# A change to a kernel

A Trainium2 kernel in raw Bass. Each change is traced through the code before it is run; then its result is given, and at the end why.

## The inputs

From the reference program:

~~~python
kernel_name = 'mk_perceiver_d2_seqx_r2_ca94e5'
~~~

The reference program's inputs, by name, type and shape:

~~~text
x: float32 [16, 64, 512]
ctx_1024: float32 [16, 512, 512]
mask_S2_ik0: int32 [512]
L0_xattn_qkv_w: float32 [1536, 512]
L0_xattn_proj_w: float32 [512, 512]
L0_xattn_proj_b: float32 [512]
L0_attn_Wq: float32 [512, 512]
L0_attn_bq: float32 [512]
L0_attn_Wk: float32 [512, 512]
L0_attn_bk: float32 [512]
L0_attn_Wv: float32 [512, 512]
L0_attn_bv: float32 [512]
L0_attn_Wp: float32 [32, 32]
L0_ffn_k0: bool [1024, 2048]
L0_ffn_k1: bool [2048, 2048]
L0_ffn_k2: bool [2048, 512]
L0_ffn_s0: float32 []
L0_ffn_s1: float32 []
L0_ffn_s2: float32 []
L1_xattn_Wq: float32 [512, 512]
L1_xattn_bq: float32 [512]
L1_xattn_Wk: float32 [512, 512]
L1_xattn_bk: float32 [512]
L1_xattn_Wv: float32 [512, 512]
L1_xattn_bv: float32 [512]
L1_attn_Wq: float32 [512, 1024]
L1_attn_bq: float32 [1024]
L1_attn_Wk: float32 [512, 1024]
L1_attn_bk: float32 [1024]
L1_attn_Wv: float32 [512, 1024]
L1_attn_bv: float32 [1024]
L1_attn_Wo: float32 [1024, 512]
L1_attn_bo: float32 [512]
L1_ffn_clip_x: float32 [1]
L1_ffn_clip_down: float32 [1]
L1_ffn_w_gate: float32 [1408, 512]
L1_ffn_w_up: float32 [1408, 512]
L1_ffn_w_down: float32 [512, 1408]
~~~

## The kernel

This version passes the check below. Parts that the changes do not touch are left out, as marked.

~~~python
from contextlib import ExitStack
import numpy as np
import concourse.bass as bass
from concourse import mybir
F32 = mybir.dt.float32
F32R = mybir.dt.float32r
F16 = mybir.dt.float16
BF16 = mybir.dt.bfloat16
U8 = mybir.dt.uint8
I32 = mybir.dt.int32
ALU = mybir.AluOpType
ACT = mybir.ActivationFunctionType
AX_X = mybir.AxisListType.X
P = 128
D = 512
KC = D // P
BATCH, SEQ = 16, 64
TOKENS = BATCH * SEQ
TILES = TOKENS // P
# ... lines 20 to 22 left out
QMAX = 127.0
ROUND = 1.5 * 2.0 ** 23
SIGN_SHIFTS = (2.0 ** -4, 2.0 ** -5)
class Core:
# ... lines 27 to 29 left out
    def sbuf(self, stack, name, shape, dtype=F32):
        return stack.enter_context(self.nc.sbuf_tensor(name, shape, dtype))
    def psum(self, stack, name, shape, dtype=F32):
        return stack.enter_context(self.nc.psum_tensor(name, shape, dtype))
    def sem(self, stack, name):
        s = self.nc.alloc_semaphore(name)
        self.sems.append(s)
        return s
# ... lines 38 to 57 left out
        sem = lambda n: core.sem(stack, f"{tag}_{n}")
        self.core, self.io, self.scale = core, io, scale
# ... lines 60 to 133 left out
def cross_attention(core, block, tag, front, qw_sb, kw_sb, m_hi, m_lo, ctx_rows, ctx_cols, qw, kw, vw, out_bias, scale, mask=None, proj=None,
                    biases=None, clip=None, x=None, identity=None, following=None, spare_weights=None, context=None, outputs=None, freed=None, successor=None):
    nc = core.nc
    xres, ident = core.xres, core.ident
# ... lines 138 to 140 left out
    with ExitStack() as st:
        sb = lambda n, s, d=F32: core.sbuf(st, f"{tag}_{n}", s, d)
        sem = lambda n: core.sem(st, f"{tag}_{n}")
# ... lines 144 to 189 left out
        bank = core.bank
        S_BANK = ET_BANK = AT_BANK = [0, 1]
# ... lines 192 to 433 left out
        def _(act):
# ... lines 435 to 439 left out
            def copy_queries(n, half):
# ... lines 441 to 443 left out
                else:
                    for a in range(2):
                        c = 2 * half + a
                        ins = act.activation(qT[:, c, :], bank[Q_BANK[half]][:, a * PT:(a + 1) * PT], ACT.Identity,
                                             bias=u_col[:, c:c + 1], scale=scale)
# ... lines 449 to 517 left out
        def _(dve):
# ... lines 519 to 530 left out
            def split_x(n):
                for s in range(2):
                    dve.wait_ge(xhi_ok, 2 * n + s + 1)
                    at = slice(s * P, (s + 1) * P)
# ... lines 535 to 648 left out
        def _(pool):
# ... lines 650 to 654 left out
            if biases is not None:
                pool.wait_ge(small_in, 16 * n_small)
                pool.memset(ones[:, :], 1.0).then_inc(prep, 1)
                for n, (mix, weights, by) in enumerate(((q_mix, qw_sb, bk_sb), (k_mix, kw_sb, bq_sb))):
                    for k in range(KC):
# ... lines 660 to 662 left out
                        part = term if k else mix
# ... lines 664 to 697 left out
class Rounding:
    def __init__(self, core, stack, io):
        nc = core.nc
        I = io["f1_wg"].shape[0]
        IC = I // P
        self.I, self.IC = I, IC
        counts = (IC, IC, KC)
        firsts = (0, IC, 2 * IC)
        maxima, steps, inverses = (core.sbuf(stack, f"f1_w_{n}", [P, sum(counts)]) for n in ("max", "step", "inv"))
# ... lines 707 to 719 left out
        for rows, cols, kept in ((io["f1_wg"], io["f1_wgT"], self.gate), (io["f1_wu"], io["f1_wuT"], self.up)):
# ... lines 721 to 734 left out
def head_attention(core, block, tag, heads, front, weights, x_done, sign_weights, sign_inputs, sign_scales):
    nc = core.nc
    xres, ident = core.xres, core.ident
    HD = D // heads
    PT = 2 * P
    PAIRS = heads // 2
    TURNS = TILES // 2
    FIRST = TURNS
    with ExitStack() as st:
        sb = lambda n, s, d=F32: core.sbuf(st, f"{tag}_{n}", s, d)
        sem = lambda n: core.sem(st, f"{tag}_{n}")
# ... lines 746 to 763 left out
        bank = core.bank
        K_BANK = [4, 5]
        Q_BANK = [0, 1]
        S_BANK = [[0, 1], [2, 3]]
# ... lines 768 to 812 left out
        def _(pe):
# ... lines 814 to 840 left out
            def scores(s, n):
                for g in (2 * n, 2 * n + 1):
                    cols = slice((g % 2) * 4 * SEQ, (g % 2 + 1) * 4 * SEQ)
# ... lines 844 to 902 left out
        def _(act):
# ... lines 904 to 908 left out
            def exponentials(i, s, n):
                act.wait_ge(max_ok, 4 * i + 2 * s + n + 1)
                for j in range(8):
                    h = 8 * n + j
                    ins = act.activation(e_sb[s][n][:, j * SEQ:(j + 1) * SEQ], bank[S_BANK[s][n]][:, j * SEQ:(j + 1) * SEQ], ACT.Exp,
                                         bias=nmax[s][:, h:h + 1], accum_out=total[s][:, h:h + 1])
# ... lines 915 to 917 left out
            def turn(i, first, last):
# ... lines 919 to 925 left out
                for g in range(2):
                    act.wait_ge(q_done, 2 * i + g + 1)
                    for a in range(2):
                        c = 2 * g + a
                        ins = act.activation(qT[:, c, :], bank[Q_BANK[g]][:, a * PT:(a + 1) * PT], ACT.Identity,
                                             bias=bq_col[:, c:c + 1])
# ... lines 932 to 955 left out
        def _(dve):
# ... lines 957 to 968 left out
            def split_x(n):
                for s in range(2):
                    dve.wait_ge(xhi_ok, 2 * (FIRST + n) + s + 1)
                    at = slice(s * P, (s + 1) * P)
# ... lines 973 to 993 left out
            def sign_scale_steps():
# ... lines 995 to 999 left out
                dve.tensor_scalar(sgn[:, 1:2], sgn[:, 1:2], -1.0, SIGN_SHIFTS[1], ALU.add, ALU.mult).then_inc(sc, 1)
                dve.tensor_tensor(s_abs[:, 0:2], s_abs[:, 0:2], scales_in[:, 0:2], ALU.max).then_inc(sc, 1)
                dve.wait_ge(sc, 5)
                dve.tensor_tensor(s_abs[:, 3:4], s_abs[:, 0:1], s_abs[:, 1:2], ALU.mult).then_inc(sc, 1)
                dve.wait_ge(sc, 6)
                dve.tensor_scalar(out_scale[:, :], s_abs[:, 3:4], scales_in[:, 2:3], 4.0 * 2.0 / (SIGN_SHIFTS[0] * SIGN_SHIFTS[1]),
                                  ALU.mult, ALU.mult).then_inc(sc, 1)
                dve.wait_ge(sc, 7)
            def turn(i, first, last):
# ... lines 1009 to 1020 left out
                dve.tensor_tensor(expanded[:, i, :], upper[:, i, :], lower[:, i, :], ALU.subtract).then_inc(sign_ok, 1)
# ... lines 1022 to 1026 left out
                if not first:
                    for s in range(2):
                        at = bass.ts(2 * i + s - 2, P)
                        dve.wait_ge(fhi_ok, 2 * i + s - 1)
                        dve.tensor_tensor(fT_lo[:, :, at], as_chunks(bank[F_BANK[s]][:, :]), fT_hi[:, :, at],
                                          ALU.subtract).then_inc(flo_ok, 1)
# ... lines 1033 to 1049 left out
                for s in range(2):
                    dve.memset(core.spare[:, 4 + s:5 + s], 0.0)
                    kept = core.stats[:, 2 * i + s, :] if last else fstats[:, s, :]
                    dve.bn_stats(kept, xres[:, 2 * i + s, :]).then_inc(next_stats, 1)
# ... lines 1054 to 1068 left out
        def _(pool):
            def rstd(n):
                pool.wait_ge(var_ok, 2 * (FIRST + n) + 2)
                pool.tensor_tensor(mv[:, :, 2], mv[:, :, 1], core.eps[:, 0:1].to_broadcast([P, 2]), ALU.add).then_inc(rstd_ok, 1)
                pool.wait_ge(rstd_ok, 2 * (FIRST + n) + 1)
                pool.tensor_tensor(mv[:, :, 3], mv[:, :, 2], core.minus_half[:, 0:1].to_broadcast([P, 2]), ALU.pow).then_inc(rstd_ok, 1)
            def normalise_signs(n, again):
                pool.wait_ge(fvar_ok, 2 * n + 2)
                pool.tensor_tensor(fmv[:, :, 2], fmv[:, :, 1], core.eps[:, 0:1].to_broadcast([P, 2]), ALU.add).then_inc(frstd_ok, 1)
                pool.wait_ge(frstd_ok, 2 * n + 1)
                pool.tensor_tensor(fmv[:, :, 3], fmv[:, :, 2], core.minus_half[:, 0:1].to_broadcast([P, 2]), ALU.pow).then_inc(frstd_ok, 1)
                pool.wait_ge(frstd_ok, 2 * n + 2)
                for s in range(2):
                    if again:
                        pool.wait_ge(fT_done, 2 * n + s - 1)
                    pool.tensor_scalar(fn[s][:, :], xres[:, 2 * n + s, :], fmv[:, s, 0:1], fmv[:, s, 3:4],
                                       ALU.subtract, ALU.mult).then_inc(fn_ok, 1)
# ... lines 1086 to 1088 left out
            def turn(i, first, last, again=True):
                if not first:
                    normalise_signs(i - 1, again)
                for s in range(2):
                    pool.wait_ge(xn_ok, 2 * (FIRST + i) + s + 1)
                    pool.tensor_tensor(xres[:, 2 * i + s, :], xres[:, 2 * i + s, :], out_bias[:, :], ALU.add).then_inc(xb_ok, 1)
# ... lines 1095 to 1101 left out
class RotaryFront:
    def __init__(self, core, tag, heads, io, scale):
        F = io["s1_wv"].shape[1]
# ... lines 1105 to 1108 left out
        self.heads, self.F, self.FC, self.NB, self.scale, self.tag = heads, F, FC, NB, scale, tag
# ... lines 1110 to 1148 left out
        sem = lambda n: core.sem(None, f"{tag}_{n}")
# ... lines 1150 to 1166 left out
        cols = lambda t, n: t[:, :, n * D:(n + 1) * D]
# ... lines 1168 to 1188 left out
    def split_lo(self, dve, n):
        _, raw, hi, lo = self.pieces[n]
        dve.wait_ge(self.hi_ok, n + 1)
        dve.tensor_tensor(lo, raw, hi.bitcast(F32), ALU.subtract).then_inc(self.lo_ok, 1)
    def scale_bias(self, dve):
        dve.wait_ge(self.small_in, 16 * self.N_SMALL)
        dve.tensor_scalar(self.bq_col[:, :], self.bq_col[:, :], self.scale, None, ALU.mult).then_inc(self.scaled_ok, 1)
# ... lines 1196 to 1205 left out
    def add_bias(self, pool, xres, row):
        pool.tensor_tensor(xres[:, row, :], xres[:, row, :], self.out_bias[:, :], ALU.add).then_inc(self.xb_ok, 1)
class FfnFront:
    def __init__(self, core, tag, weights, clips):
        self.core, self.weights, self.clips, self.tag = core, weights, clips, tag
        I, IC = weights.I, weights.IC
        HT = TOKENS // 2
        with ExitStack() as early:
            sb = lambda n, s, d=F32: core.sbuf(early, f"{tag}_{n}", s, d)
            self.gT = sb("gT", [P, KC, I], BF16)
            self.uT = sb("uT", [P, KC, I], BF16)
            self.dT = sb("dT", [P, IC, D], BF16)
            self.xT_q = sb("xT_q", [P, KC, TOKENS], BF16)
            self.d_row = sb("d_row", [P, D])
# ... lines 1220 to 1222 left out
            self.plus_round = sb("plus_round", [P, 1])
# ... lines 1224 to 1227 left out
            self.a_max = sb("a_max", [P, 2])
            self.a_all = sb("a_all", [P, 2])
            self.a_step = sb("a_step", [P, 2])
            self.a_inv = sb("a_inv", [P, 2])
            self.h_max = sb("h_max", [P, 2 * IC])
            sb("unused", [P, 1128])
            self.inner = sb("inner", [P, IC, TOKENS])
            self.y32 = [sb(f"y{n}", [P, D]) for n in range(2)]
            self.xT = sb("xT", [P, KC, TOKENS])
            sb("under_stats", [P, 24])
            self.xn = [sb(f"xn{n}", [P, D]) for n in range(6)]
            self.inner_q = sb("inner_q", [P, IC, TOKENS], BF16)
            self.silu = [sb(f"silu{n}", [P, HT]) for n in range(2)]
        self.bank = [core.bank[n] for n in (2, 3, 2, 3, 6, 7, 2, 3)]
    def open_semaphores(self):
        sem = lambda n: self.core.sem(None, f"{self.tag}_{n}")
# ... lines 1244 to 1254 left out
    def load(self, sp):
        sp.dma_start(self.clip_in[:, :], self.clips.partition_broadcast(P)).then_inc(self.clips_in, 16)
        sp.dma_start(self.gT[:, :, :], self.weights.gate).then_inc(self.gate_in, 16)
        sp.dma_start(self.uT[:, :, :], self.weights.up).then_inc(self.up_in, 16)
        sp.dma_start(self.d_row[:, :], self.weights.step_row.partition_broadcast(P)).then_inc(self.row_in, 16)
        sp.dma_start(self.dT[:, :, :], self.weights.down).then_inc(self.down_in, 16)
    def transpose(self, pe, t):
        pe.wait_ge(self.xn_ok, t + 1)
        if t in (2, 3):
            pe.wait_ge(self.xT_ok, t - 1)
        if t in (6, 7):
            pe.wait_ge(self.xT_ok, t - 3)
        for k in range(KC):
            mm = pe.transpose(self.bank[t][:, k * P:(k + 1) * P], self.xn[t % 6][:, k * P:(k + 1) * P], self.core.ident[:, :])
        mm.then_inc(self.xT_done, 1)
    def copy(self, act, t):
        act.wait_ge(self.xT_done, t + 1)
        act.copy(self.xT[:, :, t * P:(t + 1) * P], self.bank[t][:, :].rearrange("p (k n) -> p k n", k=KC)).then_inc(self.xT_ok, 1)
# ... lines 1273 to 1275 left out
    def variances(self, dve, first, last):
# ... lines 1277 to 1280 left out
        dve.tensor_scalar(self.var[:, first:last], self.mv[:, first:last, 1], LN_EPS, None, ALU.add).then_inc(self.var_ok, 1)
# ... lines 1282 to 1285 left out
    def normalise(self, dve, n, t):
# ... lines 1287 to 1289 left out
        dve.tensor_scalar(self.xn[t % 6][:, :], self.core.xres[:, t, :], self.mv[:, t, 0:1], self.rstd[:, t:t + 1],
                          ALU.subtract, ALU.mult).then_inc(self.xn_ok, 1)
        dve.wait_ge(self.xn_ok, t + 1)
        dve.tensor_reduce(self.a_rows[:, t:t + 1], self.xn[t % 6][:, :], AX_X, ALU.max, apply_absolute_value=True).then_inc(self.rowmax_ok, 1)
def rotary_attention(core, block, rot, front, x_done, scale, ffn, finished):
    xres, ident = core.xres, core.ident
    heads, F, NB, FC = rot.heads, rot.F, rot.NB, rot.FC
    HD = F // heads
# ... lines 1298 to 1301 left out
    HB = D // HD
    TURNS = TILES // 2
    AHEAD = TURNS
    with ExitStack() as st:
        sem = lambda n: core.sem(st, f"{rot.tag}_{n}")
# ... lines 1307 to 1315 left out
        bank = core.bank
        S_BANK = [[0, 1], [2, 3]]
# ... lines 1318 to 1355 left out
        ffn.open_semaphores()
# ... lines 1357 to 1361 left out
        def _(pe):
# ... lines 1363 to 1383 left out
            def project_values(s, banks):
                for n in banks:
                    cols = slice(n * D, (n + 1) * D)
# ... lines 1387 to 1391 left out
            def scores(i, s, groups):
                for g in groups:
                    at = bank[S_BANK[s][g // 2]]
                    cols = slice((g % 2) * 4 * SEQ, (g % 2 + 1) * 4 * SEQ)
# ... lines 1396 to 1412 left out
            def attend(i, s):
                pe.wait_ge(att_ok, NB * (2 * i + s + 1))
                pe.wait_ge(v_ok, 2 * i + s + 1)
                for n in range(2):
                    pe.wait_ge(pT_ok, 4 * i + 2 * s + n + 1)
                    for j in range(4):
                        m = 4 * n + j
                        cols = slice(2 * m % HB * HD, (2 * m % HB + 2) * HD)
# ... lines 1421 to 1486 left out
        def _(act):
# ... lines 1488 to 1491 left out
            def turn(i, first, last=False):
                for m, (done, read, col, by) in enumerate(((k_done, k_read, bk_col, 1.0), (q_done, q_read, bq_col, scale))):
                    for g in range(GROUPS):
# ... lines 1495 to 1497 left out
                        for a in range(2):
                            c = g + GROUPS * a
                            ins = act.activation(pair[:, a, :], bank[PROJ_BANK[g]][:, a * PT:(a + 1) * PT], ACT.Identity,
                                                 bias=col[:, c:c + 1], scale=by)
# ... lines 1502 to 1514 left out
                for s in range(2):
                    for n in range(2):
                        act.wait_ge(max_ok, 4 * i + 2 * s + n + 1)
                        for j in range(8):
                            h = 8 * n + j
                            ins = act.activation(e_sb[n][:, j * SEQ:(j + 1) * SEQ], bank[S_BANK[s][n]][:, j * SEQ:(j + 1) * SEQ], ACT.Exp,
                                                 bias=nmax[s][:, h:h + 1], accum_out=total[s][:, h:h + 1])
# ... lines 1522 to 1541 left out
        def _(dve):
            def layernorm(first, n):
                for s in range(2):
                    dve.bn_stats(stats[:, s, :], xres[:, first + s, :]).then_inc(stats_ok, 1)
# ... lines 1546 to 1550 left out
                for s in range(2):
                    dve.tensor_scalar(xn[s][:, :], xres[:, first + s, :], mv[:, s, 0:1], mv[:, s, 3:4],
                                      ALU.subtract, ALU.mult).then_inc(xn_ok, 1)
            def split_x(n):
                for s in range(2):
                    dve.wait_ge(xhi_ok, 2 * n + s + 1)
                    at = slice(s * P, (s + 1) * P)
                    dve.tensor_tensor(xT_lo[:, :, at], as_chunks(bank[X_BANK[s]][:, :]),
                                      xT_hi[:, :, at].bitcast(F32), ALU.subtract).then_inc(xlo_ok, 1)
# ... lines 1560 to 1573 left out
            def negative_maxima(i, s, n):
                dve.wait_ge(s_done, 8 * i + 4 * s + 2 * n + 2)
                dve.tensor_reduce(nmax[s][:, 8 * n:8 * n + 8], bank[S_BANK[s][n]][:, :].rearrange("p (j k) -> p j k", j=8),
                                  AX_X, ALU.max, negate=True).then_inc(max_ok, 1)
            def normalise(i, s):
# ... lines 1579 to 1582 left out
                for n in range(NB):
                    dve.tensor_tensor(att[:, n * D:(n + 1) * D].rearrange("p (h e) -> p h e", e=HD),
                                      bank[AV_BANK[n]][:, :].rearrange("p (h e) -> p h e", e=HD),
                                      total[s][:, HB * n:HB * (n + 1)].rearrange("p (h o) -> p h o", o=1).to_broadcast([P, HB, HD]),
                                      ALU.mult).then_inc(att_ok, 1)
            def split_outputs(i, s):
                for n in range(NB):
                    dve.wait_ge(aT_ok, NB * (2 * i + s) + n + 1)
                    ins = dve.tensor_tensor(aT_lo[:, 4 * n:4 * n + 4, :], as_chunks(bank[AT_BANK[s][n]][:, :]),
                                            aT_hi[:, 4 * n:4 * n + 4, :].bitcast(F32), ALU.subtract)
                ins.then_inc(alo_ok, 1)
            def add_to_x(i, s):
                dve.wait_ge(y_done, 2 * i + s + 1)
                dve.wait_ge(xb_ok, 2 * i + s + 1)
                dve.tensor_tensor(xres[:, 2 * i + s, :], bank[s][:, :], xres[:, 2 * i + s, :], ALU.add).then_inc(x_ok, 1)
            def row_statistics(i, s):
                dve.wait_ge(x_ok, 2 * i + s + 2)
                dve.memset(core.spare[:, 4 + s:5 + s], 0.0)
                dve.bn_stats(core.stats[:, 2 * i + s, :], xres[:, 2 * i + s, :]).then_inc(next_stats, 1)
            def turn(i, first, last=False):
                next_first = (2 * i + 2) % TILES
                table = lambda n: tables[:, n:n + 1, :].to_broadcast([P, 8, SEQ])
                flat = lambda ap: ap.rearrange("p a (t n) -> p (a t) n", n=SEQ)
                def spread_keys(s, g):
                    if 4 * s + g >= 2:
                        dve.wait_ge(s_done, 8 * i + 4 * s + g - 1)
                    for a in range(AB):
                        ins = dve.tensor_tensor(
                            k_diag[g % 2][:, a, :, :].rearrange("p b (j n) -> p b j n", j=4),
                            kT[:, g, a, s * P:(s + 1) * P].rearrange("p (b o n) -> p b o n", o=1, n=SEQ).to_broadcast([P, 2, 4, SEQ]),
                            spread[:, :].rearrange("p (b j o) -> p b j o", b=1, o=1).to_broadcast([P, 2, 4, SEQ]), ALU.mult)
                    ins.then_inc(kd_ok, 1)
                for n in range(2 * GROUPS):
# ... lines 1616 to 1620 left out
                    for t in range(2):
                        ins = dve.tensor_tensor(flat(prods[t]), flat(pair[:, :, :]), table(t), ALU.mult)
# ... lines 1623 to 1636 left out
                if last:
                    dve.memset(ffn.plus_round[:, :], ROUND).then_inc(ffn.set_ok, 1)
                    dve.wait_ge(next_stats, 2 * i)
                    ffn.variances(dve, 0, 2 * i)
# ... lines 1641 to 1643 left out
                if last:
                    ffn.normalise(dve, 0, 0)
                    ffn.normalise(dve, 0, 1)
# ... lines 1647 to 1653 left out
                if last:
                    for t in range(2, 2 * i):
                        ffn.normalise(dve, 0, t)
                add_to_x(i, 0)
                if last:
                    row_statistics(i, 0)
                    dve.wait_ge(next_stats, 2 * i + 1)
                    ffn.variances(dve, 2 * i, 2 * i + 1)
                split_outputs(i, 1)
                if last:
                    ffn.normalise(dve, 1, 2 * i)
# ... lines 1665 to 1672 left out
            ffn.variances(dve, TILES - 1, TILES)
            ffn.normalise(dve, 2, TILES - 1)
        @block.gpsimd
        def _(pool):
            def rstd(n):
                pool.wait_ge(var_ok, 2 * n + 2)
                pool.tensor_tensor(mv[:, :, 2], mv[:, :, 1], core.eps[:, 0:1].to_broadcast([P, 2]), ALU.add).then_inc(rstd_ok, 1)
                pool.wait_ge(rstd_ok, 2 * n + 1)
                pool.tensor_tensor(mv[:, :, 3], mv[:, :, 2], core.minus_half[:, 0:1].to_broadcast([P, 2]), ALU.pow).then_inc(rstd_ok, 1)
            def turn(i, first, last=False):
                for s in range(2):
                    if not first:
                        pool.wait_ge(xn_ok, 2 * (i + AHEAD) + s + 1)
                        rot.add_bias(pool, xres, 2 * i + s)
                for n in range(2 * GROUPS):
                    dst = (kT if n < GROUPS else qT)[:, n % GROUPS, :, :]
                    pool.wait_ge(prod_ok, 8 * i + n + 1)
                    pool.tensor_tensor(dst[:, 0, :], prods[0][:, 0, :], prods[1][:, 1, :], ALU.subtract)
                    pool.tensor_tensor(dst[:, 1, :], prods[1][:, 0, :], prods[0][:, 1, :], ALU.add).then_inc(rope_ok, 1)
                if first:
                    rot.split_lo(pool, 3 * NB)
                if last:
                    ffn.roots(pool, 0, 0, TILES - 2)
                    ffn.roots(pool, 1, TILES - 2, TILES - 1)
                    ffn.roots(pool, 2, TILES - 1, TILES)
# ... lines 1698 to 1703 left out
def sign_mlp(core, block, tag, w0_sb, bits, xT_hi, xT_lo, w1, w2, sgn, out_scale, bits_read, finished, rounding):
    nc = core.nc
    xres, ident = core.xres, core.ident
    H = w1.shape[0] * P
    HC = H // P
    HALVES = 2
    HT = TOKENS // HALVES
    RAW = KC
    PART_TURNS = tuple((2 * n, 2 * n + 1) for n in range(13)) + ((26,), (), ())
    with ExitStack() as st:
        sb = lambda n, s, d=F32: core.sbuf(st, f"{tag}_{n}", s, d)
        sem = lambda n: core.sem(st, f"{tag}_{n}")
# ... lines 1716 to 1718 left out
        a_hi = sb("a_hi", [P, HC, HT], F16)
        a_lo = sb("a_lo", [P, HC, HT], F16)
# ... lines 1721 to 1726 left out
        b_hi = sb("b_hi", [P, HC, HT], F16)
        b_lo = sb("b_lo", [P, HC, HT], F16)
        act32 = [sb(f"act{n}", [P, HT]) for n in range(2)]
# ... lines 1730 to 1732 left out
        x_bank, h_bank, y_bank = core.bank[0:2], core.bank[2:4], core.bank[4:6]
# ... lines 1734 to 1766 left out
        def _(sp):
# ... lines 1768 to 1797 left out
            for n, (m, a) in enumerate(parts):
                part = matrices[m]["parts"][a]
                if a == 0:
                    if n:
                        sp.wait_ge(scaled_ok, n)
                    sp.dma_start(inv_row[:, 0:part["span"]], rounding.inverse_row[m].partition_broadcast(P)).then_inc(inv_in, 16)
                if n >= 2:
                    sp.wait_ge(rounded_ok, 2 * (n - 1))
                sp.dma_start(raw_part[n % 2][:, 0:part["width"]], part["src"]).then_inc(part_in[n % 2], 16)
# ... lines 1807 to 1816 left out
        def _(pe):
# ... lines 1818 to 1823 left out
            def hidden(first, k_chunks, weights, hi, lo, cols):
                with pe.Fori(0, HC // 2) as i:
                    for s in range(2):
# ... lines 1827 to 1829 left out
                        for n, part in enumerate((hi, lo)):
                            for k in range(k_chunks):
                                if k_chunks == HC:
                                    await_part(n, k, first)
                                mm = pe.matmul(h_bank[s][:, :], weights(2 * i + s, k), part[:, k, cols],
                                               start=(n == 0 and k == 0), stop=(n == 1 and k == k_chunks - 1))
                        mm.then_inc(h_done, 1)
            def transpose_last():
                for s in range(2):
                    pe.wait_ge(xn_ok, s + 1)
                    for k in range(KC):
                        mm = pe.transpose(x_bank[s][:, k * P:(k + 1) * P], xn[s][:, k * P:(k + 1) * P], ident[:, :])
                    mm.then_inc(xT_done, 1)
            for half in range(HALVES):
# ... lines 1844 to 1846 left out
                hidden(2 * half * HC, KC, lambda f, k: w0_sb[:, k, bass.ts(f, P)], xT_hi, xT_lo, slice(half * HT, (half + 1) * HT))
                if half == 0:
                    transpose_last()
                hidden((2 * half + 1) * HC, HC, lambda f, k: w1_sb[:, f, k, :], a_hi, a_lo, slice(0, HT))
                if half == 0:
                    pe.wait_ge(w2_ok, W2_RAW)
                for t in range(HT // P):
                    pe.wait_ge(y_read, half * (HT // P) + t + 1)
                    for n, part in enumerate((b_hi, b_lo)):
                        for k in range(HC):
                            if t == 0:
                                await_part(n, k, (2 * half + 2) * HC)
                            mm = pe.matmul(y_bank[t % 2][:, :], part[:, k, t * P:(t + 1) * P], w2_sb[:, k, :],
# ... lines 1860 to 1862 left out
        def _(act):
            act.preload_act_table(ACT.Relu)
            for layer in range(2 * HALVES):
                if layer == 1:
                    for s in range(2):
                        act.wait_ge(xT_done, s + 1)
                        act.copy(xT_hi[:, :, (TILES - 2 + s) * P:(TILES - 1 + s) * P],
                                 x_bank[s][:, :].rearrange("p (k n) -> p k n", k=KC)).then_inc(xhi_ok, 1)
                with act.Fori(0, HC // 2) as i:
                    for s in range(2):
                        act.wait_ge(h_done, layer * HC + 2 * i + s + 1)
                        act.wait_ge(hlo_ok, layer * HC + 2 * i + s + 1)
                        act.activation(act32[s][:, :], h_bank[s][:, :], ACT.Relu, scale=sgn[:, layer % 2:layer % 2 + 1]).then_inc(h_read, 1)
        @block.vector
        def _(dve):
# ... lines 1878 to 1880 left out
            for s in range(2):
                dve.tensor_scalar(xn[s][:, :], xres[:, TILES - 2 + s, :], mv[:, s, 0:1], rstd[:, s:s + 1],
                                  ALU.subtract, ALU.mult).then_inc(xn_ok, 1)
            def split_last():
                for s in range(2):
                    dve.wait_ge(xhi_ok, s + 1)
                    at = slice((TILES - 2 + s) * P, (TILES - 1 + s) * P)
                    dve.tensor_tensor(xT_lo[:, :, at], x_bank[s][:, :].rearrange("p (k n) -> p k n", k=KC), xT_hi[:, :, at],
                                      ALU.subtract).then_inc(xlo_ok, 1)
            def row_maxima(which):
                for n in which:
                    m, c = rows[n]
                    dve.wait_ge(row_in[n % RAW], 16 * (n // RAW + 1))
                    dve.tensor_reduce(w_max[m][:, c:c + 1], row_slots[n % RAW][:, :], AX_X, ALU.max, apply_absolute_value=True).then_inc(wmax_ok, 1)
            def long_maximum(c):
                dve.wait_ge(long_in, 16 * (c + 1))
                dve.tensor_reduce(w_max[2][:, c:c + 1], long_slot[:, :], AX_X, ALU.max, apply_absolute_value=True).then_inc(lmax_ok, 1)
            def weight_steps():
                dve.wait_ge(wmax_ok, len(rows))
                dve.wait_ge(lmax_ok, LONG)
                dve.tensor_scalar(rounding.all_step, rounding.all_max, 1.0 / QMAX, None, ALU.mult).then_inc(wstep_ok, 1)
# ... lines 1902 to 1904 left out
            def round_part(n):
# ... lines 1906 to 1910 left out
                dve.tensor_tensor(raw_cols, raw_cols, inv_row[:, matrices[m]["parts"][a]["at"]], ALU.mult).then_inc(scaled_ok, 1)
                dve.wait_ge(scaled_ok, n + 1)
                dve.tensor_scalar(raw_cols, raw_cols, ROUND, None, ALU.add).then_inc(rounded_ok, 1)
# ... lines 1914 to 1916 left out
                dve.tensor_scalar(out_cols, raw_cols, ROUND, None, ALU.subtract).then_inc(rounded_ok, 1)
            def split_hidden(first, n, s, hi, lo):
# ... lines 1919 to 1921 left out
                dve.tensor_tensor(lo[:, n, :], act32[s][:, :], hi[:, n, :], ALU.subtract).then_inc(hlo_ok, 1)
            for half in range(HALVES):
                for layer in range(2):
# ... lines 1925 to 1928 left out
                    if layer == 1:
                        for n in range(HC):
                            split_hidden(first, n, n % 2, hi, lo)
                            if half == 1:
                                for part in PART_TURNS[n]:
                                    round_part(part)
# ... lines 1935 to 1944 left out
                for t in range(HT // P):
                    dve.wait_ge(y_done, half * (HT // P) + t + 1)
                    tile = half * (HT // P) + t
                    dve.scalar_tensor_tensor(xres[:, tile, :], y_bank[t % 2][:, :], out_scale[:, 0:1], xres[:, tile, :],
                                             ALU.mult, ALU.add).then_inc(y_read, 1)
            dve.wait_ge(y_read, TILES + 2)
        @block.gpsimd
        def _(pool):
            pool.memset(core.spare[:, 1:2], 0.0).then_inc(h_read, 2)
            pool.memset(core.spare[:, 2:3], 0.0).then_inc(y_read, 2)
            pool.memset(core.spare[:, 3:4], 0.0).then_inc(hlo_ok, 2)
            pool.wait_ge(var_ok, 2)
            pool.tensor_tensor(var[:, :], mv[:, :, 1], core.eps[:, 0:1].to_broadcast([P, 2]), ALU.add).then_inc(rstd_ok, 1)
            pool.wait_ge(rstd_ok, 1)
            pool.tensor_tensor(rstd[:, :], var[:, :], core.minus_half[:, 0:1].to_broadcast([P, 2]), ALU.pow).then_inc(rstd_ok, 1)
            for f in range(HC):
                if f < 4:
                    pool.wait_ge(h_done, 4 * f + 3)
                else:
                    pool.wait_ge(h_done, HC + f - 3)
                pool.wait_ge(raw_in[f % RAW], 16 * (f // RAW + 1))
                pool.tensor_scalar(w1_sb[:, f, :, :], raw[f % RAW].rearrange("p (k f) -> p k f", k=HC), 2.0, -1.0,
                                   ALU.mult, ALU.add).then_inc(w1_ok, 1)
            nc.clear_and_free_semaphores(finished)
            for n in range(W2_RAW):
                pool.wait_ge(raw_in[n], 16 * (HC // RAW + 1))
                k = H // D
                pool.tensor_scalar(w2_sb[:, k * n:k * n + k, :], raw[n].rearrange("p (k f) -> p k f", k=k), 2.0, -1.0,
                                   ALU.mult, ALU.add).then_inc(w2_ok, 1)
        return {"weights": (h_done, 3 * HC), "context": (h_done, 4 * HC), "rest": (y_read, TILES + 2)}
def quantized_ffn(core, block, ffn, out):
# ... lines 1976 to 1992 stand in the diff
        xq_ok = sem("xq_ok")
        steps_ok = sem("steps_ok")
        g_done = sem("g_done")
        silu_ok = sem("silu_ok")
        h_ok = sem("h_ok")
        hmax_ok = sem("hmax_ok")
        hr_a = sem("hr_a")
        hr_b = sem("hr_b")
# ... lines 2001 to 2015 stand in the diff
                for s in range(HALVES):
                    if i:
                        pe.wait_ge(h_ok, 2 * (i - 1) + s + 1)
                    for w, bank in ((gT, g_bank), (uT, u_bank)):
                        for k in range(KC):
# ... lines 2021 to 2026 stand in the diff
                for s in range(HALVES):
                    for k in range(KC):
                        pe.wait_ge(xq_ok, KC * s + k + 1)
# ... lines 2030 to 2047 stand in the diff
            act.wait_ge(astep_ok, 2)
            act.wait_ge(xT_ok, TILES)
            for s in range(HALVES):
                for k in range(KC):
                    at = slice(s * HT, (s + 1) * HT)
                    act.activation(xT[:, k, at], xT[:, k, at], ACT.Identity, bias=plus_round[:, 0:1], scale=a_inv[:, 0:1]).then_inc(xr_a, 1)
            act.wait_ge(steps_ok, 2)
            for i in range(IC):
                for s in range(HALVES):
# ... lines 2057 to 2071 stand in the diff
                dve.reciprocal(a_inv[:, n:n + 1], a_step[:, n:n + 1]).then_inc(astep_ok, 1)
                dve.wait_ge(astep_ok, 2 * n + 2)
            activation_step(0)
            for n in range(HALVES * KC):
                k, at = n % KC, slice(n // KC * HT, (n // KC + 1) * HT)
                dve.wait_ge(xr_a, n + 1)
                dve.tensor_scalar(xT_q[:, k, at], xT[:, k, at], ROUND - QMAX - 1.0, ROUND, ALU.max, ALU.subtract).then_inc(xr_b, 1)
                dve.wait_ge(xr_b, n + 1)
                dve.tensor_scalar(xT_q[:, k, at], xT_q[:, k, at], QMAX, None, ALU.min).then_inc(xq_ok, 1)
                if n == KC - 1:
# ... lines 2082 to 2127 stand in the diff
        core.xres = core.sbuf(stack, "xres", [P, TILES, D])
        core.ident = core.sbuf(stack, "ident", [P, P])
        core.minus_half = core.sbuf(stack, "minus_half", [P, 1])
        core.eps = core.sbuf(stack, "eps", [P, 1])
        core.stats = core.sbuf(stack, "stats", [P, TILES, 6])
        core.spare = core.sbuf(stack, "spare", [P, 8])
        core.bank = [core.psum(stack, f"bank{n}", [P, D]) for n in range(8)]
        core.identity_b = io["identity_b"]
        core.spread = io["spread"]
        rows = lambda w: w.rearrange("(c p) n -> p c n", p=P)
        rounding = Rounding(core, stack, io)
        sign_stack = ExitStack()
        phases = ExitStack()
        with ExitStack() as queries_weights:
            shared = lambda n, s, d=F32: core.sbuf(queries_weights, n, s, d)
            wqT = shared("s0_wqT", [P, KC, D])
            with ExitStack() as early:
                cT0 = core.sbuf(early, "x0_cT0", [P, 2, KC, CTX])
                wk_raw, wv_raw, qw, kw = (core.sbuf(early, n, [P, KC, D]) for n in ("s0_wk_raw", "s0_wv_raw", "x0_qw", "x0_kw"))
            wk_hi, wq_hi, wk_lo, wv_lo = (shared(f"s0_{n}", [P, KC, D], F32R) for n in ("wk_hi", "wq_hi", "wk_lo", "wv_lo"))
            spare_weights = [shared(f"x0_{n}", [P, KC, D], F32R) for n in ("v_hi", "p_hi")]
            m_hi, m_lo = (shared(f"x0_{n}", [P, KC, D], F32R) for n in ("m_hi", "m_lo"))
            front = Front(core, queries_weights, "x0")
            weights = HeadWeights(core, queries_weights, "s0", m_hi, m_lo, wqT, wk_raw, wv_raw, wk_hi, wq_hi, wk_lo, wv_lo, io, 32 ** -0.5)
            context_stack = ExitStack()
            context = [[cT0, core.sbuf(context_stack, "x0_cT1", [P, 2, KC, CTX])],
                       [core.sbuf(context_stack, f"x0_cN{s}", [P, 2, MC, D]) for s in range(2)]]
# ... lines 2155 to 2163 left out
            sign_inputs = tuple(sign_stack.enter_context(nc.sbuf_tensor(f"f0_{n}", [P, KC, TOKENS], F16, side="right"))
# ... lines 2165 to 2170 left out
        finished, core.sems = core.sems, []
        freed = sign_mlp(core, block, "f0", w0, upper, *sign_inputs, io["f0_w1"], io["f0_w2"], sgn, out_scale, bits_read, finished, rounding)
        sign_stack.close()
        mlp_finished, core.sems = core.sems, []
        ffn = FfnFront(core, "f1", rounding, io["f1_clips"])
        rotary = RotaryFront(core, "s1", 16, io, 64 ** -0.5)
        with ExitStack() as st:
# ... lines 2178 to 2191 left out
            rotary_attention(core, block, rotary, front, (x_done, TILES + 2), rotary.scale, ffn, mlp_finished)
        quantized_ffn(core, block, ffn, io["out"])
        phases.close()
def layout(inp):
# ... lines 2196 to 2205 left out
    io = {
        "x": c(np.asarray(inp["x"]).reshape(TOKENS, D)),
# ... lines 2208 to 2245 left out
def kernel(**inputs):
# ... lines 2247 to 2250 left out
    io = {n: nc.dram_tensor(f"in_{n}_dram", a.shape, mybir.dt.from_np(a.dtype), kind="ExternalInput").ap() for n, a in arrays.items()}
    io["out"] = nc.dram_tensor(OUT, (TOKENS, D), F32, kind="ExternalOutput").ap()
# ... lines 2253 to 2255 left out
~~~

## The check

Each version is built for the chip and then run in the instruction-level simulator with its race detector on. The run must end, and the outputs must be finite and agree with the reference within bounds. A version can fail by a data race, a semaphore race, a deadlock, NaN or inf, wrong values, a read of memory that it has not written, or a refusal by the build. The simulator fills memory that was never written with NaN and refuses most reads of bytes that still belong to an earlier tile.

## Change 1, to the kernel above

~~~diff
--- before.py
+++ after.py
@@ -1976,17 +1976,25 @@
     xres, weights = core.xres, ffn.weights
     IC = weights.IC
     HALVES, HT = 2, TOKENS // 2
+    FIRST = (0, 3, 7, IC)
+    PIECES = [(0, slice(a, b)) for a, b in zip(FIRST, FIRST[1:])] + [(t, slice(0, IC)) for t in range(1, TILES)]
+    ADDED = TILES - 2
+    HD = D // 2
     with ExitStack() as st:
         sem = lambda n: core.sem(st, f"{ffn.tag}_{n}")
-        xT, inner, inner_q, y32, gT, uT, dT, d_row, xT_q, silu = (ffn.xT, ffn.inner, ffn.inner_q, ffn.y32, ffn.gT, ffn.uT, ffn.dT, ffn.d_row,
+        xT, inner, inner_q, gT, uT, dT, d_row, xT_q, silu = (ffn.xT, ffn.inner, ffn.inner_q, ffn.gT, ffn.uT, ffn.dT, ffn.d_row,
                                                                   ffn.xT_q, ffn.silu)
         plus_round, clip_s, steps, a_rows, a_max, a_all, a_step, a_inv, h_max = (ffn.plus_round, ffn.clip_s, ffn.steps, ffn.a_rows, ffn.a_max,
                                                                                  ffn.a_all, ffn.a_step, ffn.a_inv, ffn.h_max)
+        flat = xT[:, :, :].rearrange("p k n -> p (k n)")
+        y32 = [flat[:, t * D:(t + 1) * D] for t in range(TILES)]
+        half_bank = [core.bank[3], core.bank[0]]
         x_bank, g_bank, u_bank = core.bank[2:4], core.bank[4:6], core.bank[6:8]
         gate_in, up_in, down_in, row_in = ffn.gate_in, ffn.up_in, ffn.down_in, ffn.row_in
         xT_ok, clip_ok, set_ok, rowmax_ok = ffn.xT_ok, ffn.clip_ok, ffn.set_ok, ffn.rowmax_ok
         amax_ok = sem("amax_ok")
         all_ok = sem("all_ok")
+        spread_done = sem("spread_done")
         astep_ok = sem("astep_ok")
         xr_a = sem("xr_a")
         xr_b = sem("xr_b")
@@ -2001,15 +2009,24 @@
         hq_ok = sem("hq_ok")
         y_done = sem("y_done")
         y_ok = sem("y_ok")
+        half_done = sem("half_done")
+        half_ok = sem("half_ok")
         sum_ok = sem("sum_ok")
+        rows_stored = [sem(f"rows_stored{t}") for t in range(ADDED)]
         stored = sem("stored")
         @block.sync
         def _(sp):
             out_v = out.rearrange("(t p) d -> t p d", p=P)
-            for t in range(TILES):
-                sp.wait_ge(sum_ok, t + 1)
-                sp.dma_start(out_v[t, :, :], xres[:, t, :]).then_inc(stored, 16)
-            sp.wait_ge(stored, 16 * TILES)
+            sp.wait_ge(xr_a, 1)
+            for t in range(ADDED):
+                sp.dma_start(out_v[t, :, :], xres[:, t, :]).then_inc(rows_stored[t], 16)
+            sp.wait_ge(sum_ok, 1)
+            sp.dma_start(out_v[ADDED, :, :], xres[:, ADDED, :]).then_inc(stored, 16)
+            for n in range(2):
+                cols = slice(n * HD, (n + 1) * HD)
+                sp.wait_ge(sum_ok, n + 2)
+                sp.dma_start(out_v[ADDED + 1, :, cols], xres[:, ADDED + 1, cols]).then_inc(stored, 16)
+            sp.wait_ge(stored, 16 * (TILES + 1))
         @block.tensor
         def _(pe):
             def gate_and_up(i):
@@ -2021,6 +2038,9 @@
                             mm = pe.matmul(bank[s][:, :], w[:, k, i * P:(i + 1) * P],
                                            xT_q[:, k, s * HT:(s + 1) * HT], start=(k == 0), stop=(k == KC - 1))
                     mm.then_inc(g_done, 1)
+            def spread_maxima(n):
+                pe.wait_ge(amax_ok, n + 1)
+                pe.transpose(core.bank[0][:, n * P:(n + 1) * P], a_max[:, n:n + 1].to_broadcast([P, P]), core.ident[:, :]).then_inc(spread_done, 1)
             def first_gate_and_up():
                 pe.wait_ge(gate_in, 16)
                 pe.wait_ge(up_in, 16)
@@ -2030,18 +2050,30 @@
                         for w, bank in ((gT, g_bank), (uT, u_bank)):
                             mm = pe.matmul(bank[s][:, :], w[:, k, 0:P], xT_q[:, k, s * HT:(s + 1) * HT], start=(k == 0), stop=(k == KC - 1))
                     mm.then_inc(g_done, 1)
+            spread_maxima(0)
             first_gate_and_up()
             for i in range(1, IC):
                 gate_and_up(i)
+            spread_maxima(1)
             pe.wait_ge(down_in, 16)
-            for t in range(TILES):
-                pe.wait_ge(hq_ok, t + 1)
+            for t in range(TILES - 1):
+                if t:
+                    pe.wait_ge(hq_ok, len(FIRST) - 1 + t)
                 if t >= 2:
                     pe.wait_ge(y_ok, t - 1)
                 for k in range(IC):
+                    if t == 0 and k in FIRST:
+                        pe.wait_ge(hq_ok, FIRST.index(k) + 1)
                     mm = pe.matmul(x_bank[t % 2][:, :], inner_q[:, k, t * P:(t + 1) * P], dT[:, k, :],
                                    start=(k == 0), stop=(k == IC - 1))
                 mm.then_inc(y_done, 1)
+            pe.wait_ge(hq_ok, len(PIECES))
+            pe.wait_ge(y_ok, TILES - 2)
+            for n in range(2):
+                for k in range(IC):
+                    mm = pe.matmul(half_bank[n][:, 0:HD], inner_q[:, k, TOKENS - P:TOKENS], dT[:, k, n * HD:(n + 1) * HD],
+                                   start=(k == 0), stop=(k == IC - 1))
+                mm.then_inc(half_done, 1)
         @block.scalar
         def _(act):
             act.wait_ge(set_ok, 1)
@@ -2057,15 +2089,17 @@
                     act.wait_ge(g_done, 2 * i + s + 1)
                     act.activation(silu[s][:, :], g_bank[s][:, :], ACT.Silu, scale=steps[0][:, i:i + 1]).then_inc(silu_ok, 1)
             act.wait_ge(astep_ok, 4)
-            for t in range(TILES):
-                at = slice(t * P, (t + 1) * P)
-                act.activation(inner[:, :, at], inner[:, :, at], ACT.Identity, bias=plus_round[:, 0:1], scale=a_inv[:, 1:2]).then_inc(hr_a, 1)
+            for t, chunks in PIECES:
+                part = inner[:, chunks, t * P:(t + 1) * P]
+                act.activation(part, part, ACT.Identity, bias=plus_round[:, 0:1], scale=a_inv[:, 1:2]).then_inc(hr_a, 1)
         @block.vector
         def _(dve):
             dve.wait_ge(rowmax_ok, TILES)
             dve.tensor_reduce(a_max[:, 0:1], a_rows[:, :], AX_X, ALU.max).then_inc(amax_ok, 1)
             def activation_step(n):
                 dve.wait_ge(clip_ok, 1)
+                dve.wait_ge(spread_done, n + 1)
+                dve.tensor_reduce(a_all[:, n:n + 1], core.bank[0][:, n * P:(n + 1) * P], AX_X, ALU.max).then_inc(all_ok, 1)
                 dve.wait_ge(all_ok, n + 1)
                 dve.scalar_tensor_tensor(a_step[:, n:n + 1], clip_s[:, n:n + 1], 1.0 / QMAX, a_all[:, n:n + 1], ALU.mult, ALU.mult).then_inc(astep_ok, 1)
                 dve.wait_ge(astep_ok, 2 * n + 1)
@@ -2082,46 +2116,58 @@
                     for m in range(2):
                         dve.tensor_scalar(steps[m][:, :], weights.w_step[m], a_step[:, 0:1], None, ALU.mult).then_inc(steps_ok, 1)
             dve.wait_ge(steps_ok, 2)
-            for i in range(IC):
-                for s in range(HALVES):
-                    dve.wait_ge(silu_ok, 2 * i + s + 1)
-                    dve.scalar_tensor_tensor(inner[:, i, s * HT:(s + 1) * HT], u_bank[s][:, :], steps[1][:, i:i + 1], silu[s][:, :],
-                                             ALU.mult, ALU.mult).then_inc(h_ok, 1)
-                for s in range(HALVES):
-                    dve.wait_ge(h_ok, 2 * i + s + 1)
-                    dve.tensor_reduce(h_max[:, 2 * i + s:2 * i + s + 1], inner[:, i, s * HT:(s + 1) * HT], AX_X, ALU.max,
-                                      apply_absolute_value=True).then_inc(hmax_ok, 1)
+            def multiply(i, s):
+                dve.wait_ge(silu_ok, 2 * i + s + 1)
+                dve.scalar_tensor_tensor(inner[:, i, s * HT:(s + 1) * HT], u_bank[s][:, :], steps[1][:, i:i + 1], silu[s][:, :],
+                                         ALU.mult, ALU.mult).then_inc(h_ok, 1)
+            def maximum(i, s):
+                dve.wait_ge(h_ok, 2 * i + s + 1)
+                dve.tensor_reduce(h_max[:, 2 * i + s:2 * i + s + 1], inner[:, i, s * HT:(s + 1) * HT], AX_X, ALU.max,
+                                  apply_absolute_value=True).then_inc(hmax_ok, 1)
+            for i in range(IC - 1):
+                multiply(i, 0)
+                multiply(i, 1)
+                maximum(i, 0)
+                maximum(i, 1)
+            for s in range(HALVES):
+                multiply(IC - 1, s)
+                maximum(IC - 1, s)
             dve.wait_ge(hmax_ok, HALVES * IC)
             dve.tensor_reduce(a_max[:, 1:2], h_max[:, :], AX_X, ALU.max).then_inc(amax_ok, 1)
             activation_step(1)
             def scale_outputs(t):
                 dve.wait_ge(y_done, t + 1)
-                if t >= 2:
-                    dve.wait_ge(sum_ok, t - 1)
-                dve.scalar_tensor_tensor(y32[t % 2][:, :], x_bank[t % 2][:, :], a_step[:, 1:2], d_row[:, :], ALU.mult, ALU.mult).then_inc(y_ok, 1)
+                dve.scalar_tensor_tensor(y32[t], x_bank[t % 2][:, :], a_step[:, 1:2], d_row[:, :], ALU.mult, ALU.mult).then_inc(y_ok, 1)
+            def scale_half(n):
+                cols = slice(n * HD, (n + 1) * HD)
+                dve.wait_ge(half_done, n + 1)
+                dve.scalar_tensor_tensor(y32[TILES - 1][:, cols], half_bank[n][:, 0:HD], a_step[:, 1:2], d_row[:, cols],
+                                         ALU.mult, ALU.mult).then_inc(half_ok, 1)
+                dve.wait_ge(half_ok, n + 1)
+                dve.tensor_tensor(xres[:, TILES - 1, cols], xres[:, TILES - 1, cols], y32[TILES - 1][:, cols], ALU.add).then_inc(sum_ok, 1)
             dve.wait_ge(row_in, 16)
-            for t in range(TILES):
+            for n, (t, chunks) in enumerate(PIECES):
                 at = slice(t * P, (t + 1) * P)
-                dve.wait_ge(hr_a, t + 1)
-                dve.tensor_scalar(inner_q[:, :, at], inner[:, :, at], ROUND - QMAX - 1.0, ROUND, ALU.max, ALU.subtract).then_inc(hr_b, 1)
-                dve.wait_ge(hr_b, t + 1)
-                dve.tensor_scalar(inner_q[:, :, at], inner_q[:, :, at], QMAX, None, ALU.min).then_inc(hq_ok, 1)
+                part, rounded = inner[:, chunks, at], inner_q[:, chunks, at]
+                dve.wait_ge(hr_a, n + 1)
+                dve.tensor_scalar(rounded, part, ROUND - QMAX - 1.0, ROUND, ALU.max, ALU.subtract).then_inc(hr_b, 1)
+                dve.wait_ge(hr_b, n + 1)
+                dve.tensor_scalar(rounded, rounded, QMAX, None, ALU.min).then_inc(hq_ok, 1)
                 if t >= 2:
                     scale_outputs(t - 2)
-            for t in range(TILES - 2, TILES):
+            for t in (ADDED, ):
                 scale_outputs(t)
+                dve.wait_ge(y_ok, t + 1)
+                dve.tensor_tensor(xres[:, t, :], xres[:, t, :], y32[t], ALU.add).then_inc(sum_ok, 1)
+            for n in range(2):
+                scale_half(n)
         @block.gpsimd
         def _(pool):
-            def all_partitions(n):
-                pool.wait_ge(amax_ok, n + 1)
-                pool.partition_all_reduce(a_all[:, n:n + 1], a_max[:, n:n + 1], P, bass.bass_isa.ReduceOp.max).then_inc(all_ok, 1)
-            all_partitions(0)
-            all_partitions(1)
-            def add_outputs(t):
+            out_v = out.rearrange("(t p) d -> t p d", p=P)
+            for t in range(ADDED):
+                pool.wait_ge(rows_stored[t], 16)
                 pool.wait_ge(y_ok, t + 1)
-                pool.tensor_tensor(xres[:, t, :], xres[:, t, :], y32[t % 2][:, :], ALU.add).then_inc(sum_ok, 1)
-            for t in range(TILES):
-                add_outputs(t)
+                pool.dma_start(out_v[t, :, :], y32[t], accum_op=ALU.add).then_inc(stored, 16)
 def program(nc, io):
     with ExitStack() as stack:
         core = Core(nc)
~~~

### Trace

1. The hunks, in order.
- Hunk 1: adds `FIRST`, `PIECES` (3 pieces of tile 0, then tiles 1..7, 10 in all), `ADDED` = 6, `HD` = 256. `y32` becomes eight 512-column slices of `xT`. `half_bank` = banks 3 and 0. New semaphore `spread_done`.
- Hunk 2: new `half_done`, `half_ok`, `rows_stored[0..5]`. SP stores `xres` tiles 0..5 early, then tile 6, then two halves of tile 7, and ends on `stored` ≥ 144.
- Hunk 3: `spread_maxima(n)`, a PE transpose of broadcast `a_max[:, n]` into bank 0, columns n·128..(n+1)·128.
- Hunk 4: calls to it; the down loop runs t = 0..6 with piecewise `hq_ok` waits; tile 7 goes in halves into banks 3 and 0.
- Hunk 5: ACT rounds `inner` by `PIECES`; DVE reduces bank 0 into `a_all`.
- Hunk 6: DVE reorders the last multiply/maximum, drops the `sum_ok` wait, adds tiles 6 and 7 itself. Pool loses `partition_all_reduce` and the adds, and issues accumulating DMAs into `out`.

2. Counts. `hr_a`, `hr_b`, `hq_ok` each reach 10. For t = 0 the PE waits at k = 0, 3, 7 for `hq_ok` 1, 2, 3, matching pieces 0:3, 3:7, 7:IC; `IC` in `FIRST` is never hit as k < IC. `IC` is `io["f1_wg"].shape[0] // P`; the split presumes IC > 7. For t = 1, `len(FIRST) - 1 + t` = 4, and tile 1 is piece index 3, count 4. For t = 6 the wait is 9; tile 7 waits `len(PIECES)` = 10. These agree.

3. `stored`. Increments: six Pool DMAs, one for tile 6, two for tile 7: 9 × 16 = 144 = `16 * (TILES + 1)`. The only wait is for the full total, so no partial count can meet it. One feature is new: `stored` is incremented both by SP DMAs (HWDGE) and by Pool DMAs (SWDGE). The Trainium skill, "DMA: Bandwidth & Descriptors", advises a dedicated semaphore that is 0 at first DMA use. When the Pool DMA for t = 0 issues, after `y_ok` ≥ 1, `stored` is 0, as SP's first increment of it follows `sum_ok` ≥ 1, much later. Whether the builder forbids the two queue types sharing one semaphore is not printed; this stays an open risk.

4. Deadlock? DVE calls `scale_outputs(t - 2)` after piece t: after tile 2 (`hq_ok` = 5) it waits `y_done` ≥ 1, which needs `hq_ok` ≥ 3, already met. PE t = 2 waits `hq_ok` 5 and `y_ok` 1, both produced. After tile 7 (`hq_ok` = 10) DVE runs `scale_outputs(5)`, `y_ok` = 6. PE t = 6 needs `y_ok` ≥ 5; the halves need `y_ok` ≥ 6. `scale_outputs(6)` needs `y_done` 7. `sum_ok` goes 1 (tile 6), 2, 3 (halves), matching SP's waits 1, 2, 3. `spread_maxima(0)` waits `amax_ok` 1, from DVE's first reduce, before DVE waits `spread_done` 1. No cycle forms.

5. Bank 0, first transpose. The previous reader is `add_to_x(i, 0)` in `rotary_attention`, reading `bank[s]`, on DVE. The chain: `x_ok` → `row_statistics` → `next_stats` → `variances` → `normalise` → `rowmax_ok` = 8 → `amax_ok` 1 → `pe.wait_ge(amax_ok, n + 1)`. `ffn.bank` uses 2, 3, 6, 7, so the FFN transposes never touch bank 0. The DVE read waits `spread_done`, n + 1.

6. Bank 0, second transpose and later. It writes columns 128..256 after `amax_ok` 2, which follows `dve.wait_ge(all_ok, 1)`, so the first reduce has completed. The half matmul n = 1 writes bank 0 columns 0..256 after `hq_ok` ≥ 10, which descends from `all_ok` 2 through `astep_ok` 4 and `hr_a`. It has `start=(k == 0)`, so the transposed maxima are overwritten.

7. Bank 3. `x_bank[1]` was last read by `scale_outputs(5)`; `pe.wait_ge(y_ok, TILES - 2)` = 6 covers it. While PE writes bank 0 for n = 1, DVE reads bank 3 for n = 0, or bank 2 for tile 6: different banks. Bank 2 for t = 6 waits `y_ok` ≥ 5, the read of tile 4.

8. The broadcast transpose. The input is `[P, P]` with step 0 along the free dimension, in[p, j] = a_max[p]; the output is out[j, p] = a_max[p], fp32 into fp32 PSUM. A free-axis max gives the global maximum in every partition, equal to the removed `partition_all_reduce`. Partition dim 0 still steps one row, the operand is in SBUF and the output in PSUM, which is legal for PE. Whether a zero step is allowed on this operand, the Trainium skill does not say. The writer of `a_max[:, n]` is the reduce incrementing `amax_ok`.

9. `y32` inside `xT`. `xT` holds 4 × 1024 = 4096 floats per partition; eight slices of 512 fill it exactly. Earlier accesses: ACT copies and rounds (`xr_a` up to 8), DVE reads (`xr_b` up to 8, each waited on by DVE itself before `xq_ok`). The first write to `y32[0]` is on DVE after those waits. Each slice is written once, so dropping `dve.wait_ge(sum_ok, t - 1)` leaves no reuse. Pool DMAs read `y32[t]` after `y_ok` ≥ t + 1; DVE reads `y32[6]` after `y_ok` 7 and the halves after `half_ok`.

10. Early stores of `xres` 0..5. SP waits `xr_a` ≥ 1, which follows ACT's `astep_ok` 2 and `xT_ok` 8; these descend from the normalising of all eight tiles, which follows the last residual writes. Nothing writes tiles 0..5 afterwards, since the Pool adds are gone. Concurrent accesses are reads only.

11. DRAM order. The Trainium skill, "DMA: Bandwidth & Descriptors", says an accumulating DMA must come from GpSimd and must wait for the earlier DMA's semaphore on the same bytes. It is issued by `pool`, after `pool.wait_ge(rows_stored[t], 16)`, one semaphore per tile. The result is xres + y in fp32, the same sum as before. Tiles 6 and 7 write disjoint rows and columns.

12. DVE neighbours. The reduce into `a_all` is followed by the `all_ok` wait. `multiply(IC-1, 0)`, `maximum(IC-1, 0)`, `multiply(IC-1, 1)` keep their indices: `h_ok` counts 2i+s+1 in the same order. In `scale_half`, the add for n = 0 (columns 0..256) is followed by a write of `y32[7]` columns 256..512, disjoint. Both SBUF inputs of each add start at partition 0. Ten semaphores are added; the total lies in left-out lines.

13. Weighing. No count, bank or buffer fault follows from the printed lines. The remaining risks are build-side: `stored` shared by SP and Pool DMAs, and the zero-step transpose operand. The riskiest new access is the accumulating DMA into `out_v[t]`, closed by `pool.wait_ge(rows_stored[t], 16)` and `pool.wait_ge(y_ok, t + 1)`. The forecast is a pass.

Verdict before the run: it passes the check (chance of passing: 66 in 100).

### Result

The version failed with a semaphore race.

~~~text
SemaphoreRace: SP (I-7636) increments semaphore 225:f1_stored from 96 to 112 and is not ordered after Pool (I-8282)'s wait for it >= 96, which can be met by Pool (I-8253) (incremented it to 16), Pool (I-8256) (incremented it to 32), Pool (I-8259) (incremented it to 48), Pool (I-8262) (incremented it to 64), Pool (I-8265) (incremented it to 80), Pool (I-8268) (incremented it to 96) and also by Pool (I-8256) (incremented it to 32), Pool (I-8259) (incremented it to 48), Pool (I-8262) (incremented it to 64), Pool (I-8265) (incremented it to 80), Pool (I-8268) (incremented it to 96) and this update: on hardware the wait may pass after either.
~~~

## Trying a fix

Pool (I-8282) waits for `f1_stored` >= 96, the sum of its six accumulating DMAs: I-8253, 8256, 8259, 8262, 8265, 8268. No printed Pool line waits on `stored`; likely the end of Pool's stream waits for its own DMAs. SP (I-7636), likely the tile 6 store, also adds 16. Five Pool DMAs plus it make 96 as well, so the wait may pass with I-8253 unfinished. SP issues that store after `sum_ok` >= 1, which orders it neither after Pool's wait nor after all six completions. The change's Pool line ending `.then_inc(stored, 16)` set this off; step 3 saw the sharing but took SP's 144 for the only wait. Each issuer needs its own count. Delaying SP's last stores would lose their overlap. `rows_stored[t]` is incremented by SP alone.

~~~diff
--- before.py
+++ after.py
@@ -2015,4 +2015,5 @@
         rows_stored = [sem(f"rows_stored{t}") for t in range(ADDED)]
         stored = sem("stored")
+        rows_added = sem("rows_added")
         @block.sync
         def _(sp):
@@ -2027,5 +2028,6 @@
                 sp.wait_ge(sum_ok, n + 2)
                 sp.dma_start(out_v[ADDED + 1, :, cols], xres[:, ADDED + 1, cols]).then_inc(stored, 16)
-            sp.wait_ge(stored, 16 * (TILES + 1))
+            sp.wait_ge(stored, 16 * (TILES + 1 - ADDED))
+            sp.wait_ge(rows_added, 16 * ADDED)
         @block.tensor
         def _(pe):
@@ -2168,5 +2170,5 @@
                 pool.wait_ge(rows_stored[t], 16)
                 pool.wait_ge(y_ok, t + 1)
-                pool.dma_start(out_v[t, :, :], y32[t], accum_op=ALU.add).then_inc(stored, 16)
+                pool.dma_start(out_v[t, :, :], y32[t], accum_op=ALU.add).then_inc(rows_added, 16)
 def program(nc, io):
     with ExitStack() as stack:
~~~

`rows_added` gets six increments, 96 in all, from Pool alone, so a wait for 96 needs every one. `stored` keeps SP's three, 48, which equals 16 * (8 + 1 - 6). SP ends on both totals, so no output DMA is left unwaited. The new cost is one semaphore beside number 225, of 256 in hardware. The simulator reached these DMAs, but an output mismatch could still be hidden behind the race. A pass is likely. Chance of passing: 88 in 100.

The patched version passed the check.

The run confirms that, with Pool's six increments on `rows_added`, no race is left that the check reports; it was not run on a chip. That cures the fault: each total now comes from one engine, and SP still ends after all nine DMAs. The patch gives up one semaphore and no overlap. Which lines hold Pool's wait, and that I-7636 is the tile 6 store, were guesses at lines not shown, marked likely; the pass does not show them.

## Why change 1 failed

The rule comes from the message: a wait for at least a count must be met by one set of increments, unless the uncounted increment is ordered after the wait or after all the increments that it counted. The Trainium skill, "DMA: Bandwidth & Descriptors", warns likewise of two DMAs in flight that share one semaphore.

In the passing kernel only SP incremented `stored`, and the printed wait was the full `16 * TILES`.

On a chip the wait could pass early. SP's wait for 144 still covers all nine DMAs, and what I-8282 guards is not printed, so harm is unsettled (not run).

The trace in hindsight. Step 3 went wrong: "The only wait is for the full total, so no partial count can meet it." The Pool wait at 96 is not printed, so missing it carries no blame. The step did note that SP and Pool DMAs now share `stored`, but tested only that it is 0 at the first Pool DMA, and even that rested on timing ("much later"): no printed wait orders SP's first increment after that DMA. It did not ask whether the two streams are ordered against each other at the end.

Step 13 filed this as "build-side" and forecast a pass; the message is a semaphore race, not a refusal. The counts in steps 2 to 4 (10 pieces, 9 × 16 = 144, `sum_ok` 1 to 3) recount correctly. Step 12's "Ten semaphores are added" does not: the diff adds nine (`spread_done`, `half_done`, `half_ok` and the six `rows_stored`), a slip that played no part in the failure. The second risk, the zero-step transpose operand, remains in the patched version and was accepted by build and simulator; on a chip it is not run.

To carry over. When a change lets DMAs from two engines increment one semaphore, give each engine a dedicated one, as the skill advises, and check for each wait on a semaphore that every increment the wait does not count is ordered after the wait or after all the increments that it counts. Where neither holds, a wait below the grand total, including one for a single engine's own subtotal that the kernel text does not show, can be met by the other engine's increment.
